# A change to a kernel

A Trainium2 kernel in raw Bass. Each change is traced through the code before it is run; then its result is given, and at the end why.

## The inputs

From the reference program:

~~~python
kernel_name = 'mk_recurrent_d1_jaxref_r8_2f67fb'
~~~

The reference program's inputs, by name, type and shape:

~~~text
L0_attn_x: float32 [4, 512, 128]
L0_attn_W_dkv: float32 [128, 32]
L0_attn_W_uk: float32 [32, 512]
L0_attn_W_uv: float32 [32, 512]
L0_attn_W_dq: float32 [128, 64]
L0_attn_W_uq: float32 [64, 512]
L0_attn_W_qr: float32 [64, 256]
L0_attn_W_kr: float32 [128, 32]
L0_attn_W_out: float32 [512, 128]
L0_attn_idx_wq: float32 [128, 256]
L0_attn_idx_wk: float32 [128, 64]
L0_attn_idx_w: float32 [4]
L0_attn_raw_delta: float32 [16]
L0_ffn_wqkv: float32 [2, 128, 1536]
L0_ffn_q_scale: float32 [2, 64]
L0_ffn_k_scale: float32 [2, 64]
L0_ffn_wo: float32 [2, 512, 128]
L0_ffn_ln_g: float32 [2, 128]
L0_ffn_ln_b: float32 [2, 128]
L0_ffn_w1: float32 [2, 128, 682]
L0_ffn_b1: float32 [2, 682]
L0_ffn_w2: float32 [2, 341, 128]
L0_ffn_b2: float32 [2, 128]
~~~

## The kernel

This version passes the check below. Parts that the changes do not touch are left out, as marked.

~~~python
from contextlib import ExitStack
import numpy as np
import concourse.bass as bass
from concourse import mybir
B, L, D = 4, 512, 128
P = 128
TILES = L // P
WIN = 64
NW_T = P // WIN
CKV, CQ, ROPE, HALF = 32, 64, 32, 16
HEADS, DH = 8, 64
IDX_HEADS = 4
TOPK = 96
FAR = TOPK - WIN
LAYERS = 2
INNER = HEADS * DH
HID = 341
HCH = [(0, 128), (128, 128), (256, HID - 256)]
PAIRS = HEADS // 2
SLOTS = 2 * WIN
# ... lines 21 to 24 left out
class Columns:
    def __init__(self):
        self.at, self.n = {}, 0
    def add(self, name, width):
        self.at[name] = (self.n, self.n + width)
        self.n += width
def layout():
# ... lines 32 to 41 left out
    for name, width in (("sel", 2 * P), ("mask_a", 3 * P)):
        r.add(name, width)
# ... lines 44 to 50 stand in the diff
        w.add(name, width)
    s = Columns()
    for name, width in (("uqT", HEADS * CQ), ("ukT", HEADS * CKV), ("uvT", HEADS * CKV), ("out", HEADS * D)):
        s.add(name, width)
    return c, r, w, s
def constants():
    c, r, _, _ = layout()
    a, rot = np.zeros((P, c.n), np.float32), np.zeros((P, r.n), np.float32)
    def put(name, v):
        to, at = (a, c.at) if name in c.at else (rot, r.at)
# ... lines 61 to 68 stand in the diff
    half = np.arange(0, DH, 2, dtype=np.float32)
    inv = (1.0 / np.float32(10000.0) ** (half / np.float32(DH))).astype(np.float32)
    fr = (t[:, None] * inv[None, :]).astype(np.float32).astype(np.float64)
    fr = np.concatenate([fr, fr], 1)
    base = (half.astype(np.float64) + 0.4 * DH) / (1.4 * DH)
# ... lines 74 to 82 stand in the diff
    sgn = np.where(p % ROPE < HALF, -1.0, 1.0)
    th = theta[p % HALF]
    col = np.arange(P)
# ... lines 86 to 101 left out
    row = np.arange(P) // HEADS
# ... lines 103 to 119 left out
        self.full, self.jobs, self.read = full, {}, None
    def start(self, pe, b, job, read, count):
        assert (b, job) not in self.jobs, (b, job)
        self.jobs[b, job] = len(self.jobs) + 1
        if self.read:
            pe.wait_ge(*self.read)
        self.read = read(b, count)
    def more(self, b, job):
        self.jobs[b, job] = len(self.jobs) + 1
    def nth(self, b, job):
        return self.jobs[b, job]
class Signal:
    def __init__(self, sem, a_pass):
        self.sem, self.a_pass = sem, a_pass
    def __call__(self, b, count):
        return self.sem, b * self.a_pass + count
class Signals:
    def __init__(self, make):
        def sem(name, a_pass):
            return Signal(make(name), a_pass)
# ... lines 140 to 151 left out
        self.hT_hi_ready = sem("hT_hi_ready", 4)
        self.sq_ready = sem("sq_ready", 16)
# ... lines 154 to 162 stand in the diff
        self.prob_ready = sem("prob_ready", 8)
        self.recip_ready = sem("recip_ready", 8)
# ... lines 165 to 168 left out
        self.sqh_ready = sem("sqh_ready", 2)
# ... lines 170 to 229 left out
def spin(nc, k, bank, count):
    for _ in range(count):
        nc.tensor.matmul(bank, k.spin_w, k.spin_x, start=True, stop=True)
def project(nc, b, k, scope):
    F, BF, U32 = mybir.dt.float32, mybir.dt.bfloat16, mybir.dt.uint32
    ALU, ACT, AX = mybir.AluOpType, mybir.ActivationFunctionType, mybir.AxisListType
    a, C, W = k.sems, k.C, k.W
    def sb(name, shape, dt=F):
        return k.sb(f"{name}_{b}", shape, dt, scope)
# ... lines 239 to 241 left out
    relu = sb("relu", [P, 2, 2, far_at[TILES]])
    qiT, kiT = sb("qiT", [P, 2, L]), sb("kiT", [P, L])
# ... lines 244 to 253 stand in the diff
    nmax = sb("nmax", [P, TILES, HEADS])
    rsum, rrec = sb("rsum", [P, TILES, HEADS]), sb("rrec", [P, TILES, HEADS])
    pT, oT = sb("pT", [P, 2, HEADS, P]), sb("oT", [P, PAIRS, L])
# ... lines 257 to 259 left out
    lnr, hn, rn, gl, hid = spare[:, 0, :], spare[:, 1, :], spare[:, 2, :], spare[:, 3:5, :], spare[:, 5:8, :]
    rX, rY, rZ, rW, rU = k.rX, k.rY, k.rZ, k.rW, k.rU
    def pair(n):
        return (k.X, rX) if n % 2 == 0 else (k.Y, rY)
    def half(par):
        return slice(DH * par, DH * par + DH)
# ... lines 266 to 282 stand in the diff
            mm = nc.tensor.matmul
            rZ.start(pe, b, "xnT", a.xnT_ready, 1)
# ... lines 285 to 291 stand in the diff
                for c in range(2):
                    last = mm(k.X[:, c, :], W("idxq", c * P, P), k.xnT[:, WIN:], start=True, stop=True)
                last.then_inc(rX.full, 1)
            def index_keys():
                pe.wait_ge(*a.xnT_ready(b, 1))
                rY.start(pe, b, "ki", a.ki_ready, 1)
                mm(k.Y[:, 0, :], W("idxk2"), k.xnT[:, WIN:], start=True, stop=True).then_inc(rY.full, 1)
            def index_scores(i, hp):
# ... lines 300 to 302 left out
                reg, r = pair(hp)
# ... lines 304 to 318 left out
            def latent_windows():
                pe.wait_ge(*a.xnT_ready(b, 1))
                rW.start(pe, b, "ckvs", a.ckvs_ready, 1)
                for i in range(TILES):
                    for w, weight in ((0, "dkv4"), (1, "dkv4"), (1, "kr4")):
                        at, to = i * P + WIN * w, 96 * i + 32 * w + (32 if weight == "kr4" else 0)
                        last = mm(k.Wb[:, to:to + 32], k.xnT[:, at:at + P], W(weight, 0, 32), start=True, stop=True)
                last.then_inc(rW.full, 1)
            def shifted(count):
# ... lines 328 to 356 stand in the diff
                if i == 0:
                    shifted(2 * l + 1)
                mm(k.Ub, hT[:, WIN + i * P:WIN + (i + 1) * P], W("qkv", l * 3 * INNER + 2 * INNER, INNER),
                   start=True, stop=True).then_inc(rU.full, 1)
            def scores(l, i, cs):
                reg, r = pair(i)
                pe.wait_ge(*a.normed(b, NQK * l + 2 * cs[-1] + 2))
                if 0 in cs:
                    r.start(pe, b, f"s{l}.{i}", a.prob_ready, TILES * l + i + 1)
                    for par in range(2):
                        mm(reg[:, par, :].rearrange("p (c s) -> p c s", c=PAIRS), C("ident_bf").bitcast(BF),
# ... lines 368 to 380 stand in the diff
                pe.wait_ge(*a.prob_normed(b, TILES * l + i + 1))
                for h in range(HEADS):
                    last = nc.tensor.transpose(k.Z[:, h // 4, (h % 4) * P:(h % 4 + 1) * P], S[:, i, h, :], C("ident"))
                last.then_inc(rZ.full, 1)
# ... lines 385 to 403 left out
                    last = mm(k.Ub[:, tile(i)], W("wo", (l * PAIRS + c) * D, D), oT[:, c, tile(i)],
                              start=(c == 0), stop=(c == PAIRS - 1))
                last.then_inc(rU.full, 1)
            def centre(l):
                rX.start(pe, b, f"centred{l}", a.hn_ready, l + 1)
                shifted(2 * l + 2)
                mm(k.X[:, 0, :], C("centre"), hT[:, WIN:], start=True, stop=True).then_inc(rX.full, 1)
# ... lines 411 to 417 stand in the diff
                r.start(pe, b, f"up{l}.{j}", a.hid_ready, 3 * l + j + 1)
                if j == 0:
# ... lines 420 to 423 left out
                mm(reg[0:n, 1, :], W("w1", l * 2 * HID + off, n), hn, start=True, stop=True).then_inc(r.full, 1)
            def down(l):
                rU.start(pe, b, f"down{l}", a.x2_ready, l + 1)
                for j, (off, n) in enumerate(HCH):
# ... lines 428 to 460 stand in the diff
            weigh_values(0, 1)
            prob_T(0, 2)
# ... lines 463 to 476 left out
            down(0)
# ... lines 478 to 519 stand in the diff
            project_heads(1, 1)
# ... lines 521 to 527 left out
        def _(sp):
            for l in range(LAYERS):
                for i in range(TILES):
                    sp.wait_ge(*a.v_ready(b, TILES * l + i + 1))
                    sp.dma_start(v[half(1), 0, i, :], v[half(0), 1, i, :]).then_inc(a.v_shifted.sem, 16)
                    if i + 1 < TILES:
                        sp.dma_start(v[half(0), 0, i + 1, :], v[half(1), 1, i, :]).then_inc(a.v_shifted.sem, 16)
# ... lines 535 to 538 left out
            sp.wait_ge(*a.far_idx_stored(b, 16 * GR))
# ... lines 540 to 546 stand in the diff
                if i >= 2:
                    pool.wait_ge(*a.far_idx_kept(b, i - 1))
                heads = relu[:, :, :, at].rearrange("p a b n -> p (a b) n")
                nc.gpsimd.tensor_tensor(heads, heads, W("idxw").unsqueeze(2).broadcast_to([P, IDX_HEADS, n]),
                                        ALU.mult).then_inc(a.pool_sum.sem, 1)
                pool.wait_ge(*a.pool_sum(b, 3 * (i - 1) + 1))
                nc.gpsimd.tensor_tensor(relu[:, 0, :, at], relu[:, 0, :, at], relu[:, 1, :, at], ALU.add).then_inc(a.pool_sum.sem, 1)
                pool.wait_ge(*a.pool_sum(b, 3 * (i - 1) + 2))
                c0 = n - P
                nc.gpsimd.tensor_tensor(score[:, i % 2, 0:n], relu[:, 0, 0, at], relu[:, 0, 1, at], ALU.add).then_inc(a.pool_sum.sem, 1)
                pool.wait_ge(*a.pool_sum(b, 3 * (i - 1) + 3))
                nc.gpsimd.tensor_tensor(score[:, i % 2, c0:n], score[:, i % 2, c0:n], C("far_mask"), ALU.add).then_inc(a.score_ready.sem, 1)
            def keep_x():
                nc.gpsimd.tensor_copy(k.x_in[:, :, :], k.x_next[:, :, :]).then_inc(a.x_kept.sem, 1)
            def rope_products():
# ... lines 562 to 575 stand in the diff
                                        rrec[:, i, :].unsqueeze(2).broadcast_to([P, HEADS, SLOTS]),
                                        ALU.mult).then_inc(a.prob_normed.sem, 1)
            add_parts(0, 0)
# ... lines 579 to 604 stand in the diff
            sum_heads(3)
# ... lines 606 to 608 left out
        def _(act):
            op = nc.scalar.activation
            act.wait_ge(rZ.full, rZ.nth(b, "xnT"))
            op(k.xnT[:, WIN:], k.Z[:, 0, :], ACT.Copy).then_inc(a.xnT_ready.sem, 1)
# ... lines 613 to 618 left out
            def relus(i, hp):
                reg, r = pair(hp)
                act.wait_ge(r.full, r.nth(b, f"idx{i}.{hp}"))
                op(relu[:, hp, :, far_at[i]:far_at[i + 1]], reg[:, :, 0:far_width(i)], ACT.Relu).then_inc(a.relu_ready.sem, 1)
            def shift_input():
                act.wait_ge(*a.xnT_ready(b, 1))
                op(hT[64:128, WIN:], k.xnT[64:128, WIN - 1:WIN - 1 + L], ACT.Copy).then_inc(a.hT_hi_ready.sem, 1)
            def shift_x1(l):
                act.wait_ge(*a.x1_ready(b, l + 1))
                op(hT[64:128, WIN:], x1[64:128, 0:L], ACT.Copy).then_inc(a.hT_hi_ready.sem, 1)
# ... lines 629 to 648 stand in the diff
                for h in range(HEADS):
                    last = op(S[:, i, h, :], reg[:, h // 4, (h % 4) * P:(h % 4 + 1) * P], ACT.Exp,
# ... lines 651 to 683 left out
            def rope_magnitude():
                act.wait_ge(rZ.full, rZ.nth(b, "kr"))
                op(k.soft_kr[:, :, :], k.Z, ACT.Abs).then_inc(a.kr_abs.sem, 1)
            def rope_exponential():
                act.wait_ge(*a.kr_abs(b, 1))
                op(k.soft_kr[:, :, :], k.soft_kr[:, :, :], ACT.Exp, scale=-1.0).then_inc(a.kr_exp.sem, 1)
            def rope_logarithm():
                act.wait_ge(*a.kr_exp(b, 1))
# ... lines 692 to 698 stand in the diff
            def inverse_std(l):
                act.wait_ge(*a.lnh_ready(b, l + 1))
                op(rn, lnr, ACT.Exp, scale=-0.5).then_inc(a.rstdh_ready.sem, 1)
            def gelu(l, j):
                off, n = HCH[j]
                reg, r = pair(j)
# ... lines 705 to 707 left out
                op(gl[0:n, j % 2, :], reg[0:n, 0, :], ACT.Gelu, bias=W("b1g", 3 * l + j, 1, rows=n)).then_inc(a.gelu_ready.sem, 1)
# ... lines 709 to 723 stand in the diff
            copy_v(0, 2)
# ... lines 725 to 744 left out
            rope_exponential()
# ... lines 746 to 762 stand in the diff
            relus(2, 0)
# ... lines 764 to 784 left out
        def _(dve):
            ve = nc.vector
            step = k.steps
            def link(ins):
                step[0] += 1
                ins.then_inc(a.dve_step, 1)
                dve.wait_ge(a.dve_step, step[0])
            link(ve.memset(x1[:, 0:1], 0.0))
            link(ve.memset(x2[:, 0:1], 0.0))
            def sum_heads(i):
                n, at = far_width(i), slice(far_at[i], far_at[i + 1])
                out = score[:, i % 2, 0:n]
                dve.wait_ge(*a.relu_ready(b, 2 * i + 2))
                link(ve.tensor_scalar(out, relu[:, 0, 0, at], W("idxw", 0, 1), None, ALU.mult))
                for h in range(1, IDX_HEADS):
                    link(ve.scalar_tensor_tensor(out, relu[:, h // 2, h % 2, at], W("idxw", h, 1), out, ALU.mult, ALU.add))
                link(ve.tensor_tensor(out, out, C("far_mask")[:, P - n:], ALU.add))
            def next_best(i, q):
                n, e = far_width(i), slice(8 * q, 8 * q + 8)
                out = score[:, i % 2, 0:n]
                if i and q == 0:
                    dve.wait_ge(*a.score_ready(b, i))
                link(ve.max(best[:, e], out))
                link(ve.max_index(idx_u[:, e], best[:, e], out))
                if q < FAR // 8 - 1:
                    link(ve.match_replace(out, best[:, e], out, -3.0e38))
            def keep_indices(i):
                link(ve.tensor_copy(idx_f[:, :], idx_u[:, :]))
                if i == 0:
                    link(ve.tensor_tensor(idx_f[:, :], idx_f[:, :], C("keep0"), ALU.mult))
                    link(ve.tensor_tensor(idx_f[:, :], idx_f[:, :], C("fill0"), ALU.add))
                link(ve.transpose(idx_t[:, :], idx_f[:, :]))
                ins = ve.tensor_copy(k.idx_h[:, i, :], idx_t[:, :])
                if i < TILES - 1:
                    ins.then_inc(a.far_idx_kept.sem, 1)
                    dve.wait_ge(*a.far_idx_kept(b, i + 1))
                else:
                    ins.then_inc(a.far_idx_ready.sem, 1)
            def shift_input():
                dve.wait_ge(*a.xnT_ready(b, 1))
                ve.tensor_copy(hT[0:64, WIN:], k.xnT[0:64, WIN:]).then_inc(a.hT_lo_ready.sem, 1)
            def shift_x1(l):
                dve.wait_ge(*a.x1_ready(b, l + 1))
                ve.tensor_copy(hT[0:64, WIN:], x1[0:64, 1:]).then_inc(a.hT_lo_ready.sem, 1)
# ... lines 829 to 858 stand in the diff
                ve.tensor_reduce(nmax[:, i, :], reg.rearrange("p a (h s) -> p (a h) s", h=4), AX.X, ALU.max,
# ... lines 860 to 863 left out
            def copy_o(l, i):
                dve.wait_ge(rW.full, rW.nth(b, f"o{l}.{i}"))
                ve.tensor_copy(oT[:, :, tile(i)], k.Wb.rearrange("p (c t) -> p c t", c=PAIRS)).then_inc(a.o_ready.sem, 1)
            def keep_windows():
                dve.wait_ge(rW.full, rW.nth(b, "ckvs"))
                rows = k.Wb[:, 0:TILES * 96].rearrange("p (i c) -> p i c", c=96)
# ... lines 870 to 897 left out
            def hidden(l, j):
                off, n = HCH[j]
                reg, r = pair(j)
                dve.wait_ge(r.full, r.nth(b, f"up{l}.{j} linear"))
                dve.wait_ge(*a.gelu_ready(b, 3 * l + j + 1))
                ve.scalar_tensor_tensor(hid[0:n, j, :], reg[0:n, 1, :], W("b1a", 3 * l + j, 1, rows=n),
                                        gl[0:n, j % 2, :], ALU.add, ALU.mult).then_inc(a.hid_ready.sem, 1)
            def add_hidden(l):
# ... lines 906 to 937 stand in the diff
            row_max(0, 2)
# ... lines 939 to 952 left out
            add_hidden(0)
# ... lines 954 to 991 stand in the diff
            row_max(1, 1)
            next_best(1, 3)
# ... lines 994 to 1022 left out
    a, C, W = k.sems, k.C, k.W
    def sb(name, shape, dt=F):
        return k.sb(f"{name}_{b}", shape, dt, scope)
# ... lines 1026 to 1028 left out
    rX, rY, rZ, rW, rU = k.rX, k.rY, k.rZ, k.rW, k.rU
    last_layer = LAYERS - 1
    def tile(i):
        return slice(i * P, (i + 1) * P)
# ... lines 1033 to 1165 left out
            def link(ins):
                step[0] += 1
                ins.then_inc(a.dve_step, 1)
                dve.wait_ge(a.dve_step, step[0])
# ... lines 1170 to 1232 left out
def attend(nc, b, k, scope):
    F, BF, FH = mybir.dt.float32, mybir.dt.bfloat16, mybir.dt.float16
    ALU, ACT, AX = mybir.AluOpType, mybir.ActivationFunctionType, mybir.AxisListType
    a, C, W = k.sems, k.C, k.W
    def sb(name, shape, dt=F):
        return k.sb(f"{name}_{b}", shape, dt, scope)
    QTR = FAR // RB
    NF = TILES * QTR
    COLS = SLOTS + P
    onehot = sb("onehot", [P, 2, TILES, RB * P], BF)
    KC, KA, KS = (sb(n, [P, 2, 8, GR, FAR]) for n in ("KC", "KA", "KS"))
    V, SC, PT = sb("V", [P, 2, 8, P]), sb("SC", [P, 2, 4, NW_T, COLS]), sb("PT", [P, 2, 4, NW_T, COLS])
# ... lines 1245 to 1248 left out
    def tile(i):
        return slice(i * P, (i + 1) * P)
    def quarter(q):
        return slice(32 * q, 32 * q + 32)
# ... lines 1253 to 1672 left out
def build(nc, x_d, const_d, rot_d, weights_d, setup_d, scratch, q_scratch, out_d):
    F, BF, FH, U32 = mybir.dt.float32, mybir.dt.bfloat16, mybir.dt.float16, mybir.dt.uint32
    ALU, ACT, AX = mybir.AluOpType, mybir.ActivationFunctionType, mybir.AxisListType
    cc, rr, ww, ss = layout()
    top = ExitStack()
    with top:
        def sb(name, shape, dt=F, ctx=top):
            return ctx.enter_context(nc.sbuf_tensor(name, shape, dt))
        def sem(name):
            return top.enter_context(nc.semaphore(name))
        consts = sb("consts", [P, cc.n])
# ... lines 1684 to 1687 left out
        x_in, x_next = sb("x_in", [P, TILES, D]), sb("x_next", [P, TILES, D])
# ... lines 1689 to 1691 left out
        soft_kr = sb("soft_kr", [P, 2, L])
# ... lines 1693 to 1695 left out
        def C(name, rows=P):
            kept, at = (consts, cc.at) if name in cc.at else (rots, rr.at)
            return kept[0:rows, at[name][0]:at[name][1]]
# ... lines 1699 to 1704 stand in the diff
        PS = top.enter_context(nc.psum_tensor("PS", [P, 8, 512], F))
        X, Y, Z, Wb, Ub = PS[:, 0:2, :], PS[:, 2:4, :], PS[:, 4:6, :], PS[:, 6, :], PS[:, 7, :]
        signals = Signals(sem)
        setup_ln, setup_pool = sem("setup_ln"), sem("setup_pool")
        heads_loaded, out_loaded = sem("heads_loaded"), sem("out_loaded")
        loaded, setup_pe, setup_act, setup_dve = (sem(n) for n in ("loaded", "setup_pe", "setup_act", "setup_dve"))
        with ExitStack() as scope:
# ... lines 1712 to 1717 left out
            with nc.Block() as block:
                @block.sync
                def _(sp):
                    def weights(first, last, signal):
                        lo, hi = ww.at[first][0], ww.at[last][1]
                        sp.dma_start(wts[:, lo:hi], weights_d[:, lo:hi]).then_inc(signal, 16)
                    weights("qks", "delta", loaded)
                    sp.dma_start(consts[:, :], const_d).then_inc(loaded, 16)
                    weights("w1", "w1", loaded)
                    sp.dma_start(setw[:, :], setup_d).then_inc(loaded, 16)
# ... lines 1728 to 1734 stand in the diff
                def _(pe):
# ... lines 1736 to 1742 left out
                    for l in range(LAYERS):
                        for j, (off, n) in enumerate(HCH):
                            for half in range(2):
                                at = (3 * l + j) * 2 + half
# ... lines 1747 to 1751 left out
                def _(act):
# ... lines 1753 to 1755 left out
                    nc.scalar.activation(sig[:, 1:2], sig[:, 0:1], ACT.Sin, bias=C("negpi"),
                                         scale=float(2 * np.pi)).then_inc(setup_act, 1)
# ... lines 1758 to 1764 left out
                def _(dve):
                    n = [0]
                    def link(ins):
                        n[0] += 1
                        ins.then_inc(setup_dve, 1)
                        dve.wait_ge(setup_dve, n[0])
# ... lines 1771 to 1795 left out
                    for l in range(LAYERS):
                        w1 = W("w1", l * 2 * HID, 2 * HID)
                        link(nc.vector.tensor_scalar(w1, w1, W("lng", l, 1), None, ALU.mult))
                        for j, (_, rows) in enumerate(HCH):
                            for half, name in enumerate(("b1a", "b1g")):
                                bias, at = W(name, 3 * l + j, 1, rows=rows), (3 * l + j) * 2 + half
# ... lines 1802 to 1807 left out
                    link(nc.vector.tensor_copy(m1[:, :], PS[0:CQ, 0, 0:HEADS * CKV]))
                    link(nc.vector.tensor_copy(mo[:, :, :], PS[:, 2, 0:2 * D].rearrange("p (a d) -> p a d", a=2)))
# ... lines 1810 to 1816 stand in the diff
        k.spin_x = consts[:, cc.at["mean_ones"][0]:cc.at["centre"][1]].bitcast(BF)
# ... lines 1818 to 1820 left out
        k.rX, k.rY, k.rZ, k.rW, k.rU, k.rS = (Region(sem(f"{r}_full")) for r in ("x", "y", "z", "w", "u", "scores"))
# ... lines 1822 to 1836 left out
def kernel(**inputs):
# ... lines 1838 to 1842 left out
    _, _, ww, ss = layout()
    consts, rots = constants()
    def rows(m, n=P):
        return np.concatenate([m, np.zeros((n - m.shape[0],) + m.shape[1:], np.float32)], 0) if m.shape[0] < n else m
    def swap(m, h):
        s = m.reshape(m.shape[:-1] + (-1, 2, h))
        return s[..., ::-1, :].reshape(m.shape)
    def col(m):
        return np.ascontiguousarray(m.T)
# ... lines 1852 to 1866 stand in the diff
        "qks": qks, "lng": col(f["ln_g"]), "lnb": col(f["ln_b"]),
        "b1a": np.concatenate([chunks(r[:HID]) for r in f["b1"]], 1),
# ... lines 1869 to 1872 left out
    weights = np.ascontiguousarray(np.concatenate([pieces[n] for n in ww.at], 1))
    def by_head(m, width):
        return m.reshape(m.shape[0], HEADS, width).transpose(2, 1, 0).reshape(width, -1)
    heads = {"uqT": by_head(g["W_uq"], DH), "ukT": by_head(g["W_uk"], DH), "uvT": by_head(g["W_uv"], DH),
# ... lines 1877 to 1889 left out
~~~

## The check

Each version is built for the chip and then run in the instruction-level simulator with its race detector on. The run must end, and the outputs must be finite and agree with the reference within bounds. A version can fail by a data race, a semaphore race, a deadlock, NaN or inf, wrong values, a read of memory that it has not written, or a refusal by the build. The simulator fills memory that was never written with NaN and refuses most reads of bytes that still belong to an earlier tile. The race detector takes semaphore waits and drains, with what follows from them, as order. Queue order serves between TensorE's matmuls and transposes, except in the row-tile case below; on another engine it does not order a compute instruction's write after an earlier compute instruction's read, whatever the distance. It also counts as data races, when nothing orders them, two engines on one PSUM bank and 32-partition quadrant, reads included; two matmuls from different row tiles of one tiling mode into one bank and quadrant; and two Pool instructions in which different Q7 cores both read or both write the same 16 partitions, the cores being counted from each operand's start partition. A wait on an engine's compute instruction covers its earlier compute instructions. Most reads of SBUF or PSUM bytes last written under another tensor's name are refused, padding included.

## Change 1, to the kernel above

~~~diff
--- before.py
+++ after.py
@@ -44,7 +44,7 @@
     w = Columns()
     for name, width in (("dkv4", 128), ("dq", CQ), ("kr4", 128), ("kr4p", 128), ("idxq", IDX_HEADS * DH),
                         ("idxk2", 128), ("qr", 256), ("qrp", 256), ("qkv", LAYERS * 3 * INNER),
-                        ("rot", LAYERS * 2 * INNER), ("wo", LAYERS * 4 * D), ("w1", LAYERS * 2 * HID),
+                        ("wo", LAYERS * 4 * D), ("w1", LAYERS * 2 * HID),
                         ("w2", LAYERS * 3 * D), ("qks", LAYERS * 4), ("lng", LAYERS), ("lnb", LAYERS),
                         ("b1a", LAYERS * 3), ("b1g", LAYERS * 3), ("b2", LAYERS), ("idxw", IDX_HEADS),
                         ("delta", 1)):
@@ -61,8 +61,8 @@
         to[:, at[name][0]:at[name][1]] = v
     p = np.arange(P)
     put("ident", np.eye(P))
-    put("half_ones", (p[:, None] // DH == np.arange(32)[None, :] // 16))
-    put("pick", (p[:, None] % 32 == 16 * (p[None, :] // DH)))
+    put("half_ones", (p[:, None] // 32 == np.arange(32)[None, :] // 8))
+    put("pick", (p[:, None] % 32 == 8 * (p[None, :] // 32)))
     put("mean_ones", 1.0 / D)
     put("centre", np.eye(P) - 1.0 / D)
     t = np.arange(L, dtype=np.float32)
@@ -74,9 +74,8 @@
     power = (t.astype(np.float64) - L // 2) / float(WIN // 2)
     sc = base[None, :] ** power[:, None]
     sc = np.concatenate([sc, sc], 1)
-    sg = np.where(np.arange(DH) < DH // 2, -1.0, 1.0)
-    for name, f in (("cos_q", np.cos(fr) * sc * 8.0), ("sin_q", np.sin(fr) * sc * 8.0 * sg),
-                    ("cos_k", np.cos(fr) / sc), ("sin_k", np.sin(fr) / sc * sg)):
+    for name, f in (("cos_q", np.cos(fr) * sc * 8.0), ("sin_q", np.sin(fr) * sc * 8.0),
+                    ("cos_k", np.cos(fr) / sc), ("sin_k", np.sin(fr) / sc)):
         put(name, np.tile(f.T, (2, 1)))
     theta = 1.0 / 10000.0 ** (2.0 * np.arange(HALF) / ROPE)
     theta = theta.astype(np.float32).astype(np.float64)
@@ -154,9 +153,10 @@
         self.clip_ready = sem("clip_ready", 4)
         self.lnn_ready = sem("lnn_ready", 4)
         self.rn_ready = sem("rn_ready", 4)
-        self.parts_ready = sem("parts_ready", 16)
+        self.turned_high = sem("turned_high", 8)
+        self.parts_ready = sem("parts_ready", 8)
         self.ab_ready = sem("ab_ready", 16)
-        self.normed = sem("normed", 16)
+        self.normed = sem("normed", 8)
         self.v_ready = sem("v_ready", 8)
         self.v_shifted = sem("v_shifted", 224)
         self.max_ready = sem("max_ready", 8)
@@ -244,10 +244,10 @@
     score, best = sb("score", [P, 2, L]), sb("best", [P, FAR])
     idx_u, idx_f, idx_t = sb("idx_u", [P, FAR], U32), sb("idx_f", [P, FAR]), sb("idx_t", [P, FAR])
     hT = sb("hT", [P, WIN + L])
-    sq = sb("sq", [P, 4, L])
-    nrm = sb("nrm", [P, 2, L])
-    pa, pb = sb("pa", [P, 2, L]), sb("pb", [P, 2, L])
-    qT, kN = sb("qT", [P, PAIRS, L]), sb("kN", [P, PAIRS, WIN + L])
+    sq = sb("sq", [P, 2, 2, L])
+    nrm = sb("nrm", [P, L])
+    parts = sb("parts", [P, 2, 2, 2, L])
+    qT, kN = sb("qT", [P, 2, 2, L]), sb("kN", [P, 2, 2, WIN + L])
     v = sb("v", [P, NW_T, TILES, INNER])
     S = sb("S", [P, TILES, HEADS, SLOTS])
     latents, mags = sb("latents", [P, TILES, 2 * CKV])[:, :, :], sb("mags", [P, TILES, ROPE])[:, :, :]
@@ -266,17 +266,17 @@
     def tile(i):
         return slice(i * P, (i + 1) * P)
     def slot_of(h):
-        return PAIRS * (h % 2) + h // 2
+        return 4 * (h % 2) + 2 * (h // 4) + h // 2 % 2
     def quarter(j):
         return slice(32 * j, 32 * j + 32)
     K, Q = 0, 1
-    NQK = 2 * PAIRS
+    NQK = 4
     SHIFTS = 2 * TILES - 1
-    def part(n):
+    def group(n):
         return n // 2, n % 2
     def rotated(n):
-        c, which = part(n)
-        return kN[:, c, WIN:] if which == K else qT[:, c, :]
+        c, which = group(n)
+        return kN[:, c, :, WIN:] if which == K else qT[:, c, :, :]
     with nc.Block() as block:
         @block.tensor
         def _(pe):
@@ -285,7 +285,6 @@
             for i in range(TILES):
                 last = nc.tensor.transpose(k.Z[:, 0, tile(i)], k.xn[:, i, :], C("ident"))
             last.then_inc(rZ.full, 1)
-            spin(nc, k, k.Z[:, 1, :], 4)
             def index_queries():
                 pe.wait_ge(*a.xnT_ready(b, 1))
                 rX.start(pe, b, "qi", a.qi_ready, 1)
@@ -328,29 +327,33 @@
                 pe.wait_ge(*a.hT_lo_ready(b, count))
                 pe.wait_ge(*a.hT_hi_ready(b, count))
             def qk(l, n):
-                c, which = part(n)
-                at = (1 - which) * INNER + c * P
+                c, which = group(n)
+                at = l * 3 * INNER + (1 - which) * INNER + c * 2 * P
                 reg, r = pair(n)
                 r.start(pe, b, f"qk{l}.{n}", a.parts_ready, NQK * l + n + 1)
                 if n == 0:
                     shifted(2 * l + 1)
+                if NQK * l + n >= 2:
+                    pe.wait_ge(*a.sq_ready(b, 2 * (NQK * l + n - 1)))
                 if l == 0:
                     pe.wait_ge(k.heads_loaded, 16)
-                mm(reg[:, 0, :], W("qkv", l * 3 * INNER + at, P), hT[:, WIN:], start=True, stop=True)
-                mm(reg[:, 1, :], W("rot", l * 2 * INNER + at, P), hT[:, WIN:],
-                   start=True, stop=True).then_inc(r.full, 1)
+                for e in range(2):
+                    last = mm(reg[:, e, :], W("qkv", at + e * P, P), hT[:, WIN:], start=True, stop=True)
+                last.then_inc(r.full, 1)
             def square_sums(l, g):
                 rW.start(pe, b, f"ss{l}.{g}", a.clip_ready, 2 * l + g + 1)
-                pe.wait_ge(*a.sq_ready(b, NQK * l + 4 * g + 4))
-                for j in range(4):
-                    last = mm(k.Wb[quarter(j), :], C("half_ones"), sq[:, j, :], start=True, stop=True)
+                pe.wait_ge(*a.sq_ready(b, 2 * (NQK * l + 2 * g + 2)))
+                for e in range(2):
+                    for u in range(2):
+                        last = mm(k.Wb[quarter(2 * g + u), :], C("half_ones"), sq[:, u, e, :], start=(e == 0), stop=(e == 1),
+                                  skip_group_check=True)
                 last.then_inc(rW.full, 1)
-            def spread(l, g, p):
-                rZ.start(pe, b, f"rn{l}.{g}.{p}", a.normed, NQK * l + 4 * g + 2 * p + 2)
+            def spread(l, g):
+                rZ.start(pe, b, f"rn{l}.{g}", a.normed, NQK * l + 2 * g + 2)
                 pe.wait_ge(*a.rn_ready(b, 2 * l + g + 1))
-                for e in range(2):
-                    j = 2 * p + e
-                    last = mm(k.Z[:, e, :], C("pick")[quarter(j), :], nrm[quarter(j), g, :], start=True, stop=True)
+                for u in range(2):
+                    rows = quarter(2 * g + u)
+                    last = mm(k.Z[:, u, :], C("pick")[rows, :], nrm[rows, :], start=True, stop=True)
                 last.then_inc(rZ.full, 1)
             def values(l, i):
                 rU.start(pe, b, f"v{l}.{i}", a.v_ready, TILES * l + i + 1)
@@ -368,13 +371,16 @@
                            C("mask_f0" if i == 0 else "mask_f").bitcast(BF).unsqueeze(1).broadcast_to([P, PAIRS, SLOTS]),
                            start=True, stop=False, skip_group_check=True)
                 for c in cs:
-                    for w in range(NW_T):
-                        t0 = i * P + w * WIN
-                        for par in range(2):
-                            last = mm(reg[64 * w:64 * w + 64, par, c * P:(c + 1) * P],
-                                      qT[half(par), c, t0:t0 + WIN], kN[half(par), c, t0:t0 + SLOTS],
-                                      start=False, stop=True, skip_group_check=True)
-                if PAIRS - 1 in cs:
+                    for m in range(2):
+                        for e in range(2):
+                            for w in range(NW_T):
+                                t0 = i * P + w * WIN
+                                for par in range(2):
+                                    strip = quarter(2 * m + par)
+                                    last = mm(reg[64 * w:64 * w + 64, par, (2 * c + m) * P:(2 * c + m + 1) * P],
+                                              qT[strip, c, e, t0:t0 + WIN], kN[strip, c, e, t0:t0 + SLOTS],
+                                              start=False, stop=(e == 1), skip_group_check=True)
+                if 1 in cs:
                     last.then_inc(r.full, 1)
             def prob_T(l, i):
                 rZ.start(pe, b, f"t{l}.{i}", a.pT_ready, TILES * l + i + 1)
@@ -411,7 +417,7 @@
             def variance(l):
                 rY.start(pe, b, f"var{l}", a.lnh_ready, l + 1)
                 pe.wait_ge(*a.sqh_ready(b, l + 1))
-                mm(k.Y[:, 0, :], C("mean_ones"), sq[:, 0, :], start=True, stop=True).then_inc(rY.full, 1)
+                mm(k.Y[:, 0, :], C("mean_ones"), sq[:, 0, 0, :], start=True, stop=True).then_inc(rY.full, 1)
             def up(l, j):
                 off, n = HCH[j]
                 reg, r = pair(j)
@@ -428,33 +434,28 @@
                     pe.wait_ge(*a.hid_ready(b, 3 * l + j + 1))
                     last = mm(k.Ub, W("w2", (l * 3 + j) * D, D, rows=n), hid[0:n, j, :], start=(j == 0), stop=(j == 2))
                 last.then_inc(rU.full, 1)
+            spin(nc, k, k.Z[:, 1, :], 4)
             qk(0, 0)
             qk(0, 1)
+            square_sums(0, 0)
             qk(0, 2)
             qk(0, 3)
-            qk(0, 4)
-            square_sums(0, 0)
-            qk(0, 5)
-            qk(0, 6)
-            qk(0, 7)
-            spread(0, 0, 0)
+            spread(0, 0)
             square_sums(0, 1)
-            spread(0, 0, 1)
             values(0, 0)
-            spread(0, 1, 0)
+            spread(0, 1)
             values(0, 1)
-            spread(0, 1, 1)
-            scores(0, 0, (0, 1))
-            scores(0, 0, (2, 3))
+            scores(0, 0, (0,))
+            scores(0, 0, (1,))
             values(0, 2)
-            scores(0, 1, (0, 1))
-            scores(0, 1, (2, 3))
+            scores(0, 1, (0,))
+            scores(0, 1, (1,))
             values(0, 3)
-            scores(0, 2, (0, 1))
-            scores(0, 2, (2, 3))
+            scores(0, 2, (0,))
+            scores(0, 2, (1,))
             prob_T(0, 0)
-            scores(0, 3, (0, 1))
-            scores(0, 3, (2, 3))
+            scores(0, 3, (0,))
+            scores(0, 3, (1,))
             weigh_values(0, 0)
             prob_T(0, 1)
             index_queries()
@@ -478,42 +479,36 @@
             index_scores(0, 0)
             index_scores(0, 1)
             qk(1, 0)
+            values(1, 0)
             qk(1, 1)
-            values(1, 0)
+            square_sums(1, 0)
             qk(1, 2)
+            values(1, 1)
             qk(1, 3)
-            qk(1, 4)
-            square_sums(1, 0)
-            qk(1, 5)
-            values(1, 1)
-            qk(1, 6)
-            qk(1, 7)
-            spread(1, 0, 0)
+            spread(1, 0)
             square_sums(1, 1)
             index_scores(1, 0)
-            spread(1, 0, 1)
             index_scores(1, 1)
             index_scores(2, 0)
-            spread(1, 1, 0)
+            spread(1, 1)
             index_scores(2, 1)
             index_scores(3, 0)
-            spread(1, 1, 1)
             index_scores(3, 1)
-            scores(1, 0, (0, 1))
-            scores(1, 0, (2, 3))
+            scores(1, 0, (0,))
+            scores(1, 0, (1,))
             values(1, 2)
-            scores(1, 1, (0, 1))
-            scores(1, 1, (2, 3))
+            scores(1, 1, (0,))
+            scores(1, 1, (1,))
             latent_pair()
-            scores(1, 2, (0, 1))
+            scores(1, 2, (0,))
             values(1, 3)
             latent_windows()
-            scores(1, 2, (2, 3))
+            scores(1, 2, (1,))
             prob_T(1, 0)
-            scores(1, 3, (0, 1))
+            scores(1, 3, (0,))
             prob_T(1, 1)
             weigh_values(1, 0)
-            scores(1, 3, (2, 3))
+            scores(1, 3, (1,))
             project_heads(1, 0)
             weigh_values(1, 1)
             prob_T(1, 2)
@@ -540,7 +535,7 @@
         @block.gpsimd
         def _(pool):
             nc.gpsimd.memset(v[half(0), 0, 0, :], 0.0)
-            nc.gpsimd.memset(kN[:, :, 0:WIN], 0.0)
+            nc.gpsimd.memset(kN[:, :, :, 0:WIN], 0.0)
             def sum_heads(i):
                 n, at = far_width(i), slice(far_at[i], far_at[i + 1])
                 pool.wait_ge(*a.relu_ready(b, 2 * i + 2))
@@ -562,14 +557,17 @@
                 pool.wait_ge(*a.kr_soft(b, 1))
                 pool.wait_ge(*a.o_ready(b, TILES))
                 nc.gpsimd.tensor_tensor(pprod[:, :, :], k.soft_kr[:, :, :], k.C2("tab_a", L), ALU.mult).then_inc(a.pool_prod.sem, 1)
-            def rope_sums(done, count):
-                pool.wait_ge(*done(b, count))
+            def rope_sums():
+                pool.wait_ge(*a.ab_ready(b, 16))
                 pool.wait_ge(*a.pool_prod(b, 1))
                 nc.gpsimd.tensor_tensor(k.kb4[:, WIN:], pprod[:, 0, :], pprod[:, 1, :], ALU.add).then_inc(a.krT_ready.sem, 1)
                 pool.wait_ge(*a.krT_ready(b, 1))
             def add_parts(l, n):
+                pool.wait_ge(*a.turned_high(b, NQK * l + n + 1))
                 pool.wait_ge(*a.parts_ready(b, NQK * l + n + 1))
-                nc.gpsimd.tensor_tensor(rotated(n), pa[:, n % 2, :], pb[:, n % 2, :], ALU.add).then_inc(a.ab_ready.sem, 1)
+                turned, made = rotated(n), parts[:, n % 2, :, :, :]
+                nc.gpsimd.tensor_tensor(turned[:, 0, :], made[:, 0, 0, :], made[:, 1, 1, :], ALU.subtract).then_inc(a.ab_ready.sem, 1)
+                nc.gpsimd.tensor_tensor(turned[:, 1, :], made[:, 1, 0, :], made[:, 0, 1, :], ALU.add).then_inc(a.ab_ready.sem, 1)
             def norm_probs(l, i):
                 pool.wait_ge(*a.recip_ready(b, TILES * l + i + 1))
                 nc.gpsimd.tensor_tensor(S[:, i, :, :], S[:, i, :, :],
@@ -579,26 +577,18 @@
             add_parts(0, 1)
             add_parts(0, 2)
             add_parts(0, 3)
-            add_parts(0, 4)
-            add_parts(0, 5)
-            add_parts(0, 6)
-            add_parts(0, 7)
             keep_x()
             norm_probs(0, 0)
             norm_probs(0, 1)
             norm_probs(0, 2)
             norm_probs(0, 3)
             add_parts(1, 0)
+            rope_products()
             add_parts(1, 1)
             add_parts(1, 2)
-            rope_products()
+            sum_heads(1)
             add_parts(1, 3)
-            add_parts(1, 4)
-            add_parts(1, 5)
-            add_parts(1, 6)
-            sum_heads(1)
-            add_parts(1, 7)
-            rope_sums(a.ab_ready, 16)
+            rope_sums()
             sum_heads(2)
             norm_probs(1, 0)
             norm_probs(1, 1)
@@ -629,20 +619,24 @@
             def shift_x2(l):
                 act.wait_ge(*a.x2_ready(b, l + 1))
                 op(hT[64:128, WIN:], x2[64:128, 0:L], ACT.Copy).then_inc(a.hT_hi_ready.sem, 1)
-            def squares(l, n):
+            def squares(l, n, e):
                 reg, r = pair(n)
-                act.wait_ge(r.full, r.nth(b, f"qk{l}.{n}"))
-                if n >= 4:
+                if e == 0:
+                    act.wait_ge(r.full, r.nth(b, f"qk{l}.{n}"))
+                else:
+                    act.wait_ge(*a.turned_high(b, NQK * l + n + 1))
+                if n >= 2:
                     act.wait_ge(rW.full, rW.nth(b, f"ss{l}.0"))
                 elif l:
                     act.wait_ge(rW.full, rW.nth(b, f"ss{l - 1}.1"))
                     act.wait_ge(rY.full, rY.nth(b, f"var{l - 1}"))
-                op(sq[:, n % 4, :], reg[:, 0, :], ACT.Square).then_inc(a.sq_ready.sem, 1)
+                op(sq[:, n % 2, e, :], reg[:, e, :], ACT.Square).then_inc(a.sq_ready.sem, 1)
             def inverse_norms(l, g):
                 act.wait_ge(*a.clip_ready(b, 2 * l + g + 1))
-                op(nrm[:, g, :], nrm[:, g, :], ACT.Ln).then_inc(a.lnn_ready.sem, 1)
+                rows = nrm[half(g), :]
+                op(rows, rows, ACT.Ln).then_inc(a.lnn_ready.sem, 1)
                 act.wait_ge(*a.lnn_ready(b, 2 * l + g + 1))
-                op(nrm[:, g, :], nrm[:, g, :], ACT.Exp, scale=-0.5).then_inc(a.rn_ready.sem, 1)
+                op(rows, rows, ACT.Exp, scale=-0.5).then_inc(a.rn_ready.sem, 1)
             def exps(l, i):
                 reg, r = pair(i)
                 act.wait_ge(*a.max_ready(b, TILES * l + i + 1))
@@ -692,7 +686,7 @@
                 op(k.soft_kr[:, :, :], k.soft_kr[:, :, :], ACT.Ln, bias=1.0).then_inc(a.kr_log.sem, 1)
             def square_centred(l):
                 act.wait_ge(rX.full, rX.nth(b, f"centred{l}"))
-                op(sq[:, 0, :], k.X[:, 0, :], ACT.Square).then_inc(a.sqh_ready.sem, 1)
+                op(sq[:, 0, 0, :], k.X[:, 0, :], ACT.Square).then_inc(a.sqh_ready.sem, 1)
             def log_variance(l):
                 act.wait_ge(rY.full, rY.nth(b, f"var{l}"))
                 op(lnr, k.Y[:, 0, :], ACT.Ln, bias=C("eps")).then_inc(a.lnh_ready.sem, 1)
@@ -709,15 +703,15 @@
             def exp_ln_table():
                 nc.scalar.preload_act_table_set("natural_log_exp_and_others")
             shift_input()
-            squares(0, 0)
-            squares(0, 1)
-            squares(0, 2)
-            squares(0, 3)
-            squares(0, 4)
-            squares(0, 5)
+            squares(0, 0, 0)
+            squares(0, 0, 1)
+            squares(0, 1, 0)
+            squares(0, 1, 1)
+            squares(0, 2, 0)
+            squares(0, 2, 1)
             inverse_norms(0, 0)
-            squares(0, 6)
-            squares(0, 7)
+            squares(0, 3, 0)
+            squares(0, 3, 1)
             inverse_norms(0, 1)
             copy_v(0, 0)
             copy_v(0, 1)
@@ -746,17 +740,17 @@
             relus(0, 0)
             shift_x2(0)
             relus(0, 1)
-            squares(1, 0)
             rope_logarithm()
-            squares(1, 1)
+            squares(1, 0, 0)
+            squares(1, 0, 1)
             copy_v(1, 0)
-            squares(1, 2)
-            squares(1, 3)
-            squares(1, 4)
-            squares(1, 5)
+            squares(1, 1, 0)
+            squares(1, 1, 1)
+            squares(1, 2, 0)
+            squares(1, 2, 1)
             inverse_norms(1, 0)
-            squares(1, 6)
-            squares(1, 7)
+            squares(1, 3, 0)
+            squares(1, 3, 1)
             relus(1, 0)
             inverse_norms(1, 1)
             relus(1, 1)
@@ -829,30 +823,29 @@
             def shift_x2(l):
                 dve.wait_ge(*a.x2_ready(b, l + 1))
                 ve.tensor_copy(hT[0:64, WIN:], x2[0:64, 1:]).then_inc(a.hT_lo_ready.sem, 1)
-            def sine_part(l, n):
+            def turned(l, n, e):
                 reg, r = pair(n)
-                _, which = part(n)
-                sin = ("sin_k", "sin_q")[which]
+                c, which = group(n)
+                return ve.scalar_tensor_tensor(parts[:, n % 2, e, :, :], reg[:, e, :].unsqueeze(1).broadcast_to([P, 2, L]),
+                                               W("qks", 4 * l + 2 * (1 - which) + e, 1), k.trig("kq"[which]),
+                                               ALU.mult, ALU.mult)
+            def high_parts(l, n):
+                reg, r = pair(n)
                 dve.wait_ge(r.full, r.nth(b, f"qk{l}.{n}"))
                 if NQK * l + n >= 2:
-                    dve.wait_ge(*a.ab_ready(b, NQK * l + n - 1))
-                link(ve.scalar_tensor_tensor(pb[:, n % 2, :], reg[:, 1, :], W("qks", 4 * l + 2 * (1 - which) + 1, 1), C(sin),
-                                             ALU.mult, ALU.mult))
-            def cosine_part(l, n):
-                reg, r = pair(n)
-                _, which = part(n)
-                cos = ("cos_k", "cos_q")[which]
-                dve.wait_ge(*a.sq_ready(b, NQK * l + n + 1))
-                ve.scalar_tensor_tensor(pa[:, n % 2, :], reg[:, 0, :], W("qks", 4 * l + 2 * (1 - which), 1), C(cos),
-                                        ALU.mult, ALU.mult).then_inc(a.parts_ready.sem, 1)
+                    dve.wait_ge(*a.ab_ready(b, 2 * (NQK * l + n - 1)))
+                turned(l, n, 1).then_inc(a.turned_high.sem, 1)
+            def low_parts(l, n):
+                dve.wait_ge(*a.sq_ready(b, 2 * (NQK * l + n) + 1))
+                turned(l, n, 0).then_inc(a.parts_ready.sem, 1)
             def clip(l, g):
                 dve.wait_ge(rW.full, rW.nth(b, f"ss{l}.{g}"))
-                ve.tensor_scalar(nrm[:, g, :], k.Wb, 1.0e-24, None, ALU.max).then_inc(a.clip_ready.sem, 1)
+                ve.tensor_scalar(nrm[half(g), :], k.Wb[half(g), :], 1.0e-24, None, ALU.max).then_inc(a.clip_ready.sem, 1)
             def normalise(l, n):
-                g, j = n // 4, n % 4
-                dve.wait_ge(*a.ab_ready(b, NQK * l + n + 1))
-                dve.wait_ge(rZ.full, rZ.nth(b, f"rn{l}.{g}.{j // 2}"))
-                ve.tensor_tensor(rotated(n), rotated(n), k.Z[:, j % 2, :], ALU.mult).then_inc(a.normed.sem, 1)
+                dve.wait_ge(*a.ab_ready(b, 2 * (NQK * l + n + 1)))
+                dve.wait_ge(rZ.full, rZ.nth(b, f"rn{l}.{n // 2}"))
+                ve.tensor_tensor(rotated(n), rotated(n), k.Z[:, n % 2, :].unsqueeze(1).broadcast_to([P, 2, L]),
+                                 ALU.mult).then_inc(a.normed.sem, 1)
             def row_max(l, i):
                 reg, r = pair(i)
                 dve.wait_ge(r.full, r.nth(b, f"s{l}.{i}"))
@@ -906,32 +899,20 @@
                 dve.wait_ge(rU.full, rU.nth(b, f"down{l}"))
                 ve.scalar_tensor_tensor(x2[:, 1:], k.Ub, W("b2", l, 1), x1[:, 1:], ALU.add, ALU.add).then_inc(a.x2_ready.sem, 1)
             shift_input()
-            sine_part(0, 0)
-            cosine_part(0, 0)
-            sine_part(0, 1)
-            cosine_part(0, 1)
-            sine_part(0, 2)
-            cosine_part(0, 2)
-            sine_part(0, 3)
-            cosine_part(0, 3)
-            sine_part(0, 4)
+            high_parts(0, 0)
+            low_parts(0, 0)
+            high_parts(0, 1)
+            low_parts(0, 1)
+            high_parts(0, 2)
             clip(0, 0)
-            cosine_part(0, 4)
-            sine_part(0, 5)
-            cosine_part(0, 5)
-            sine_part(0, 6)
-            cosine_part(0, 6)
-            sine_part(0, 7)
+            low_parts(0, 2)
+            high_parts(0, 3)
             normalise(0, 0)
+            clip(0, 1)
             normalise(0, 1)
-            clip(0, 1)
+            low_parts(0, 3)
             normalise(0, 2)
             normalise(0, 3)
-            cosine_part(0, 7)
-            normalise(0, 4)
-            normalise(0, 5)
-            normalise(0, 6)
-            normalise(0, 7)
             row_max(0, 0)
             row_max(0, 1)
             recips(0, 0)
@@ -954,38 +935,26 @@
             shift_x2(0)
             sum_heads(0)
             next_best(0, 0)
-            sine_part(1, 0)
-            cosine_part(1, 0)
-            sine_part(1, 1)
-            cosine_part(1, 1)
+            high_parts(1, 0)
+            low_parts(1, 0)
             rope_softplus()
-            sine_part(1, 2)
-            cosine_part(1, 2)
-            sine_part(1, 3)
-            cosine_part(1, 3)
-            sine_part(1, 4)
+            high_parts(1, 1)
+            low_parts(1, 1)
+            high_parts(1, 2)
             next_best(0, 1)
-            cosine_part(1, 4)
-            sine_part(1, 5)
             clip(1, 0)
-            cosine_part(1, 5)
+            low_parts(1, 2)
             next_best(0, 2)
-            sine_part(1, 6)
+            high_parts(1, 3)
             next_best(0, 3)
-            cosine_part(1, 6)
-            sine_part(1, 7)
             normalise(1, 0)
+            clip(1, 1)
+            low_parts(1, 3)
             normalise(1, 1)
-            clip(1, 1)
-            cosine_part(1, 7)
+            keep_indices(0)
             normalise(1, 2)
+            next_best(1, 0)
             normalise(1, 3)
-            keep_indices(0)
-            normalise(1, 4)
-            normalise(1, 5)
-            next_best(1, 0)
-            normalise(1, 6)
-            normalise(1, 7)
             next_best(1, 1)
             row_max(1, 0)
             next_best(1, 2)
@@ -1699,6 +1668,9 @@
         def C2(tab, width):
             s = cc.at[tab + "_c"][0]
             return consts[:, s:s + 2 * width].rearrange("p (a t) -> p a t", a=2)
+        def trig(name):
+            s = cc.at["cos_" + name][0]
+            return consts[:, s:s + 2 * L].rearrange("p (a t) -> p a t", a=2)
         def W(name, lo=0, width=None, r0=0, rows=P):
             s = ww.at[name][0] + lo
             return wts[r0:r0 + rows, s:(ww.at[name][1] if width is None else s + width)]
@@ -1728,7 +1700,7 @@
                     sp.dma_start(rots[:, :], rot_d).then_inc(loaded, 16)
                     sp.dma_start(x_next[:, :, :], x_d[0:1, :, :].rearrange("a (i p) d -> p (a i) d", p=P)).then_inc(loaded, 16)
                     weights("dkv4", "qrp", loaded)
-                    weights("qkv", "rot", heads_loaded)
+                    weights("qkv", "qkv", heads_loaded)
                     weights("wo", "wo", out_loaded)
                     weights("w2", "w2", out_loaded)
                 @block.tensor
@@ -1810,7 +1782,7 @@
         nc.all_engine_barrier()
         k = Core()
         k.sb, k.C, k.W, k.PS, k.X, k.Y, k.Z, k.Wb, k.Ub = sb, C, W, PS, X, Y, Z, Wb, Ub
-        k.x_next, k.C2, k.soft_kr = x_next, C2, soft_kr
+        k.x_next, k.C2, k.trig, k.soft_kr = x_next, C2, trig, soft_kr
         k.heads_loaded, k.out_loaded = heads_loaded, out_loaded
         k.xn, k.stats, k.mv, k.rstd = xn, stats, mv, rstd
         k.spin_w = C("mean_ones").bitcast(BF)[:, 0:P]
@@ -1852,15 +1824,16 @@
     def chunks(m):
         return rows(m, 3 * P).reshape(3, P).T
     qs, ks = f["q_scale"], f["k_scale"]
-    qks = np.stack([np.concatenate([s, s]) for l in range(LAYERS)
-                    for s in (qs[l], swap(qs[l], 32), ks[l], swap(ks[l], 32))], 1)
+    qks = np.stack([np.tile(s[32 * e:32 * e + 32], 4) for l in range(LAYERS) for s in (qs[l], ks[l]) for e in range(2)], 1)
+    def by_half(w):
+        heads = w[:, :2 * INNER].reshape(D, 4, 4, 2, 32).transpose(0, 1, 3, 2, 4).reshape(D, 2 * INNER)
+        return np.concatenate([heads, w[:, 2 * INNER:]], 1)
     pieces = {
         "dkv4": np.concatenate([g["W_dkv"]] * 4, 1), "dq": g["W_dq"],
         "kr4": np.concatenate([g["W_kr"]] * 4, 1), "kr4p": np.concatenate([swap(g["W_kr"], HALF)] * 4, 1),
         "idxq": g["idx_wq"], "idxk2": np.concatenate([g["idx_wk"]] * 2, 1),
         "qr": rows(g["W_qr"]), "qrp": rows(swap(g["W_qr"], HALF)),
-        "qkv": np.concatenate(list(f["wqkv"]), 1),
-        "rot": np.concatenate([swap(w[:, :2 * INNER], 32) for w in f["wqkv"]], 1),
+        "qkv": np.concatenate([by_half(w) for w in f["wqkv"]], 1),
         "wo": np.concatenate([w.reshape(PAIRS, P, D).transpose(1, 0, 2).reshape(P, -1) for w in f["wo"]], 1),
         "w1": np.concatenate(list(f["w1"]), 1),
         "w2": np.concatenate([rows(w, 3 * P).reshape(3, P, D).transpose(1, 0, 2).reshape(P, -1) for w in f["w2"]], 1),
~~~

### Trace

1. Hunks in order.
- Columns drop "rot" from `wts`.
- `half_ones` and `pick` are recut for 32-row strips. The sign leaves `sin_q` and `sin_k`.
- Semaphore `turned_high` is new. `parts_ready` and `normed` count 8 a pass, and `ab_ready` stays at 16.
- `sq` becomes [P,2,2,L], `nrm` [P,L], and `parts` replaces `pa` and `pb`. `qT` and `kN` gain a half axis e.
- `slot_of`, `group` and `rotated` are rewritten.
- PE: `qk`, `square_sums` (bank 6), `spread` (banks 4 and 5), `scores` (banks 0-1 or 2-3), and the issue order.
- Pool: the memset of `kN`, `add_parts`, `rope_sums`, and the order.
- ACT: `squares` per e, and `inverse_norms` on half the partitions.
- DVE: `high_parts`, `low_parts`, `clip`, `normalise`, and the order.
- Host and build: `trig`, the `qkv` DMA range, `qks`, `by_half`.

2. Does the head layout stay consistent? `by_half` reshapes the 1024 q and k columns to (4 groups, 4 heads, 2 halves, 32) and puts the half before the head. `at = l * 3 * INNER + (1 - which) * INNER + c * 2 * P` plus `e * P` then selects half e of heads 4c..4c+3, head 4c+s in strip s. For h=6, `slot_of` gives 0+2+1=3. `scores` has c=1, m=1, par=0, hence bank par 0 and column block 2c+m=3. For h=5 it gives 4+2+0=6, which is bank 1, block 2. These agree.

3. Is the rotation right? `parts[..., e, :, :]` holds half e times cos and sin. The first Pool add gives low·cos − high·sin, the second high·cos + low·sin, so the removed sign is replaced by the subtract. `np.tile(f.T, (2, 1))` has period 64 and the angles repeat at 32, so each strip meets its own 32 angles. The scale column is `4 * l + 2 * (1 - which) + e`: for K, e=1, l=0 that is column 3, the second half of `ks`. `trig` needs sin right after cos in `consts`. That column order is in left-out lines, so it stays open.

4. Norms. `half_ones` column j sums strip j//8, so row 8s of a quarter holds strip s. `pick` column m takes row 8·(m//32). For g=1 and u=0 the quarter is 2, and `C("pick")[rows, :]` repeats modulo 32. e=0 starts and e=1 adds on quadrant 2g+u. The u=0 and u=1 groups are in different quadrants of bank 6, so one's start clears none of the other's bits under the PSUM page of the Trainium skill. The operands have all 128 rows, so no row tiles arise.

5. Do ACT and DVE meet on one PSUM bank in `qk`? For n=0, DVE `high_parts` reads bank 1 while ACT `squares(0,0,0)` reads bank 0. ACT e=1 waits for `turned_high` 1, and DVE `low_parts` waits for `sq_ready` 1. The banks are swapped only after both reads. For N=5, `low_parts` waits for 11, the e=0 square of that job. No overlap.

6. Is a bank refilled too early? `qk` with N=2 waits `parts_ready` 1 through `r.start` and `sq_ready` 2, both squares of job 0. N=7 waits for 12, the squares of jobs 0..5. Before `scores(0,0)`, PE has passed `square_sums(0,1)`, which waits for `sq_ready` 8. That covers the last squares on both pairs.

7. `parts` reuse: `high_parts` N=2 waits `ab_ready` 2, both Pool operations of N=0. N=7 waits for 12, jobs 0..5. `low_parts` follows on the same engine after that wait. `sq` reuse at n=2 waits for ss0. Both close.

8. Cycles? In layer 0, `clip(0, 1)` precedes `low_parts(0, 3)` on DVE. It needs ss0.1, which needs `sq_ready` 8. The last of those needs `turned_high` 4, issued by `high_parts(0, 3)` earlier on DVE. `spread(0, 0)` needs `rn_ready` 1, before `squares(0, 3, 0)` on ACT. In layer 1, `rope_products` sits after `add_parts(1, 0)` and needs the softplus, which DVE runs after `low_parts(1, 0)`. `high_parts(1, 2)` needs `ab_ready` 10, given by `add_parts(1, 0)`. No cycle appears.

9. `spread`: for g=0, quarter 0 writes bank 4 and quarter 1 writes bank 5, two row tiles in two banks. For g=1, quarters 2 and 3 write the same two banks, but `rZ.start` first waits for `normed` 2 from DVE. That wait orders row tile 2 after row tile 0.

10. `scores` asks the same question. `strip = quarter(2 * m + par)` makes each matmul contract 32 rows, with 64 output partitions `64 * w`. Trips for i=0, c=0, e=0, w=0:
- m=0, par=0: rows 0-31 into bank 0, partitions 0-63, columns 0-127.
- m=0, par=1: rows 32-63 into bank 1, same partitions.
- m=1, par=0: rows 64-95 into bank 0, partitions 0-63, columns 128-255.
- m=1, par=1: rows 96-127 into bank 1.

The two par=0 entries share bank 0 and quadrants 0 and 1 and come from row tiles 0 and 2. They have the same tile shape, so one tiling mode. Does anything order them? The loops over m, e, w and par contain no wait. The only waits are `pe.wait_ge(*a.normed(...))` before the loops and `r.start`, and the increment comes after the last matmul. Disjoint columns do not help: the PSUM page of the Trainium skill says two TensorE writes from different row tiles of one tiling mode into one bank and quadrant raise the collision, and queue order is not enough here.

11. Did the old loop have this? It read `qT[half(par), c, ...]` with 64-row contraction: row tile 0 only to bank 0 and row tile 64 only to bank 1. One row tile served each bank, so the rule was met. The new m loop puts two row tiles on each bank. The last trip (c=1, m=1) repeats it with blocks 3, and `scores(0, 1, ...)` does the same in banks 2 and 3.

12. Remaining places. The `kN` memset covers both halves' first 64 columns. `normalise` reads one PSUM input and one SBUF input, which is legal for VectorE. `clip` writes and reads the same half of the partitions. `square_centred` and `variance` both use `sq[:, 0, 0, :]`. Nothing earlier than `scores` is seen to fail.

13. Weighing: the arithmetic, counts and ordering of the new rotation close, apart from the unseen column order of the tables. The row-tile conflict in `scores` is on every schedule, since no semaphore separates m=0 from m=1, and is met at the first `scores(0, 0, (0,))`. The forecast is a data race on PSUM banks 0 and 1.

Verdict before the run: it fails with a data race (chance of passing: 4 in 100).

### Result

The version failed with a data race.

~~~text
PsumBankConflict: PSUM bank conflict (core 0): PE WRITE(PS) and the earlier PE WRITE(PS) both use PSUM bank 0, partitions 0-31, and nothing orders them: the earlier instruction is PE instruction #65 and engine PE is only synchronized with PE instructions through #55. PSUM collision: two Tensor Engine matmuls from different row tiles (stationary operands at SBUF partitions 0 and 64, tiling mode 32x64) write the same PSUM bank quadrant (partitions 0-63 and 0-63) without ordering. The PE array runs different row tiles of one tiling mode concurrently; on trn2 this is NRT error 1004 (PSUM_COLLISION) at 4 or more fp32 columns per matmul and silently wrong sums at 1-2 columns.
Prior Instruction I-290 :  PE Matmult out=[dt.float32@PS_set:[[4096, 64], [1, 128]]] in=[dt.float32@kN_0_set+576:[[2304, 32], [1, 128]], dt.float32@qT_0_set+512:[[2048, 32], [1, 64]]] start_tensor_calc=False stop_tensor_calc=True tile_size=(32, 64) tile_position=(0, 0) 
Current Instruction I-294 :  PE Matmult out=[dt.float32@PS_set+128:[[4096, 64], [1, 128]]] in=[dt.float32@kN_0_set+147456:[[2304, 32], [1, 128]], dt.float32@qT_0_set+131072:[[2048, 32], [1, 64]]] start_tensor_calc=False stop_tensor_calc=False tile_size=(32, 64) tile_position=(64, 0) 
~~~

## Trying a fix

Step 10 found this fault: PE #65, I-294, from row tile 64, and the earlier I-290, from row tile 0, both write bank 0 in mode 32x64. PE knows only its instructions through #55. A repair that keeps this loop order and these banks must order each change of m on a bank, from c=0 to c=1 too.

~~~diff
--- before.py
+++ after.py
@@ -366,5 +366,5 @@
                 pe.wait_ge(*a.normed(b, NQK * l + 2 * cs[-1] + 2))
                 if 0 in cs:
-                    r.start(pe, b, f"s{l}.{i}", a.prob_ready, TILES * l + i + 1)
+                    r.start(pe, b, f"s{l}.{i}.0", a.prob_ready, TILES * l + i + 1)
                     for par in range(2):
                         mm(reg[:, par, :].rearrange("p (c s) -> p c s", c=PAIRS), C("ident_bf").bitcast(BF),
@@ -373,4 +373,8 @@
                 for c in cs:
                     for m in range(2):
+                        block = 2 * c + m
+                        if block:
+                            pe.wait_ge(r.full, r.nth(b, f"s{l}.{i}.{block - 1}"))
+                            r.more(b, f"s{l}.{i}.{block}" if block < 3 else f"s{l}.{i}")
                         for e in range(2):
                             for w in range(NW_T):
@@ -381,6 +385,5 @@
                                               qT[strip, c, e, t0:t0 + WIN], kN[strip, c, e, t0:t0 + SLOTS],
                                               start=False, stop=(e == 1), skip_group_check=True)
-                if 1 in cs:
-                    last.then_inc(r.full, 1)
+                        last.then_inc(r.full, 1)
             def prob_T(l, i):
                 rZ.start(pe, b, f"t{l}.{i}", a.pT_ready, TILES * l + i + 1)
~~~

Each block of eight matmuls now ends in an increment of r.full, and PE waits for it before the other pair of row tiles writes the same banks. The name s{l}.{i} keeps the last of the four counts, so row_max still waits for the whole tile. All increments come from PE in order, so no semaphore race or cycle is seen. The risk is a second fault behind this one, in the unseen table order or a left-out user of the regions. Chance of passing: 82 in 100.

The patched version passed the check.

The run confirms that the self-waits in `scores` order the strip pairs; it was not run on a chip. One number before the patch was given to the wrong instruction: in the message, PE #65 is the earlier instruction, I-290 from row tile 0, and not I-294. The patch cures the fault by real order and keeps the 32-row recut. It gives up queuing a tile's four blocks back to back: PE waits three times per tile for its own matmuls. Since `m` turns inside `c`, each wait stands at a change of row tiles. The loop serves all `scores` calls, and no other printed place needs mending.

## Why change 1 failed

The rule is in the Trainium skill's PSUM page: different row tiles of one tiling mode must not write one bank and quadrant at once, and TensorE queue order does not suffice. Before the change, `half(par)` picked both the row tile and the bank, so each bank was fed by one row tile.

A chip would be harmed: the page measured error 1004 at 4 or more fp32 columns, and these matmuls have 128 (not run on a chip).

The trace in hindsight. The forecast of the trace was right, and step 10 decided it. It listed the e=0 trips, while the reported pair is e=1 of m=0 against e=0 of m=1, the same conflict. Step 11 saw why the old loop was safe, and step 9 rightly cleared `spread` through `normed` 2. Step 3 left the column order behind `trig` open. The patched version leaves that code alone and agrees with the reference within the bounds, which settles the doubt; its run also ended, which bears out step 8 in the simulator.

To carry over. When a contraction is recut into narrower row strips, list for each PSUM bank and quadrant which SBUF start partitions feed it. If two row tiles of one tiling mode reach it, look for a completion wait between them, since disjoint columns and TensorE queue order do not help.
